# A change to a kernel

A Trainium2 kernel in Tile for eight cores. Each change is traced through the code before it is run; then its result is given, and at the end why.

## The inputs

From the reference program:

~~~python
kernel_name = 'mk_adj_resnorm_d4_adj_r2_ae16e1'
~~~

The reference program's inputs, by name, type and shape, before any split over the cores:

~~~text
x: bfloat16 [16, 512, 128]
adj: bfloat16 [512, 512]
L0_gnn_alpha_train: bfloat16 [512]
L0_gnn_w: bfloat16 [128, 128]
L0_gnn_d: bfloat16 [128]
L0_gnn_fc_in_w: bfloat16 [128, 128]
L0_gnn_fc_in_b: bfloat16 [128]
L1_gnn_W1: bfloat16 [256, 128]
L1_gnn_b1: bfloat16 [256]
L1_gnn_g1: bfloat16 [256]
L1_gnn_be1: bfloat16 [256]
L1_gnn_W2: bfloat16 [128, 256]
L1_gnn_b2: bfloat16 [128]
L1_gnn_g2: bfloat16 [128]
L1_gnn_be2: bfloat16 [128]
L2_gnn_W: bfloat16 [128, 384]
L3_gnn_W: bfloat16 [128, 128]
L3_gnn_a: bfloat16 [256, 1]
~~~

## The kernel

This version passes the check below.

~~~python
from math import comb
import concourse.bass as bass
from concourse import mybir
F32 = mybir.dt.float32
BF = mybir.dt.bfloat16
AF = mybir.ActivationFunctionType
ALU = mybir.AluOpType
AX = mybir.AxisListType
ET = mybir.EngineType
GROUPS = [list(range(8))]
DT = 0.125
EPS = 1e-5
def input_shard_spec():
    return {"x": (("core_a", "core_b", "hbm"), None, None)}
def kernel(tc, ins, outs):
    nc = tc.nc
    out = outs[0]
    x, adj = ins["x"], ins["adj"]
    V, S, P, T, D = nc.vector, nc.scalar, nc.gpsimd, nc.tensor, nc.sync
    with (
        tc.tile_pool(name="sb", bufs=1) as sb,
        tc.tile_pool(name="wk", bufs=2) as wk,
        tc.tile_pool(name="ps", bufs=1, space=bass.MemoryType.PSUM) as ps,
    ):
        ms = tc.manual_schedule(engines={ET.PE, ET.Activation, ET.DVE})
        ms.__enter__()
        def bank(tag, shape, dt=F32):
            return ps.tile(shape, dt, name="p" + tag, tag=tag)
        def blk(tile_, t, u):
            return tile_[:, t].rearrange("p (q u) -> p q u", u=4)[:, :, u]
        idf = sb.tile([128, 128], F32, name="idf")
        P.memset(idf[:], 0.0)
        P.affine_select(out=idf[:], in_=idf[:], compare_op=ALU.not_equal, fill=1.0, base=0,
                        pattern=[[-1, 128]], channel_multiplier=1)
        vv = sb.tile([128, 4, 128], BF, name="vv")
        bpad = sb.tile([128, 3, 128], BF, name="bpad")
        ctab = sb.tile([128, 8, 9], F32, name="ctab")
        va = sb.tile([128, 2, 4, 4, 33], BF, name="va")
        wh = sb.tile([128, 2, 4, 129], BF, name="wh")
        P.memset(ctab[:], 0.0)
        for k in range(8):
            for p in range(8 - k):
                P.memset(ctab[:, k, p:p + 1], DT * comb(k + p, k) + (1.0 if k == 0 and p == 0 else 0.0))
            P.memset(ctab[:, k, 8:9], float(comb(8, k)))
        hm = sb.tile([128, 4], BF, name="hm")
        P.memset(hm[:], 0.0)
        for h in range(4):
            P.memset(hm[32 * h:32 * h + 32, h:h + 1], 1.0)
        P.memset(vv[:], 0.0)
        P.memset(vv[:, :, 0:1], 1.0)
        P.memset(bpad[:], 0.0)
        P.memset(va[:, :, :, :, 32:33], 1.0)
        P.memset(wh[:, :, :, 128:129], 1.0)
        A_sb = sb.tile([128, 4, 512], BF, name="A_sb")
        x_sb = sb.tile([128, 2, 4, 128], BF, name="x_sb")
        w_sb = sb.tile([128, 128], BF, name="w_sb")
        fc_sb = sb.tile([128, 128], BF, name="fc_sb")
        al_sb = sb.tile([128, 4], BF, name="al_sb")
        d_sb = sb.tile([128, 1], F32, name="d_sb")
        d_bf = sb.tile([128, 1], BF, name="d_bf")
        fb_sb = sb.tile([128, 1], BF, name="fb_sb")
        W1_sb = sb.tile([128, 2, 128], BF, name="W1_sb")
        W2_sb = sb.tile([128, 256], BF, name="W2_sb")
        gb_bf = sb.tile([128, 6], BF, name="gb_bf")
        qkv_sb = sb.tile([128, 384], BF, name="qkv_sb")
        W3_sb = sb.tile([128, 128], BF, name="W3_sb")
        a3_sb = sb.tile([128, 2], BF, name="a3_sb")
        adjv = adj.rearrange("(p t) j -> p t j", t=4)
        D.dma_start(out=w_sb[:], in_=ins["L0_gnn_w"][:, :])
        S.dma_start(out=al_sb[:], in_=ins["L0_gnn_alpha_train"].rearrange("(p t) -> p t", t=4))
        S.dma_start(out=d_bf[:], in_=ins["L0_gnn_d"].rearrange("(p o) -> p o", o=1))
        D.dma_start(out=A_sb[:, 0:2], in_=adjv[:, 0:2])
        S.dma_start(out=A_sb[:, 2:4], in_=adjv[:, 2:4])
        D.dma_start(out=fc_sb[:], in_=ins["L0_gnn_fc_in_w"][:, :])
        D.dma_start(out=x_sb[:], in_=x.rearrange("b (p t) d -> p b t d", t=4))
        D.dma_start(out=fb_sb[:], in_=ins["L0_gnn_fc_in_b"].rearrange("(p o) -> p o", o=1))
        D.dma_start(out=W1_sb[:], in_=ins["L1_gnn_W1"].rearrange("(f p) d -> p f d", p=128))
        D.dma_start(out=W2_sb[:], in_=ins["L1_gnn_W2"][:, :])
        D.dma_start(out=W3_sb[:], in_=ins["L3_gnn_W"][:, :])
        D.dma_start(out=qkv_sb[:], in_=ins["L2_gnn_W"][:, :])
        D.dma_start(out=gb_bf[:, 0:2], in_=ins["L1_gnn_g1"].rearrange("(f p) -> p f", p=128))
        D.dma_start(out=gb_bf[:, 2:4], in_=ins["L1_gnn_be1"].rearrange("(f p) -> p f", p=128))
        D.dma_start(out=gb_bf[:, 4:5], in_=ins["L1_gnn_g2"].rearrange("(p o) -> p o", o=1))
        D.dma_start(out=gb_bf[:, 5:6], in_=ins["L1_gnn_be2"].rearrange("(p o) -> p o", o=1))
        D.dma_start(out=a3_sb[:], in_=ins["L3_gnn_a"].rearrange("(c p) o -> p (c o)", p=128))
        S.preload_act_table_set("natural_log_exp_and_others")
        def gather(dst, src, pattern="R p f -> S p R f"):
            with tc.collective(replica_groups=GROUPS, shared_outs=[dst], sems=1) as cc:
                inc = cc.remote_dma_broadcast_einops(dst, src, remote_sem=cc.sems[0], repeat=pattern)
                cc.wait_inc(cc.sems[0], inc, acquire=[dst])
        def mm(o, lhsT, rhs, start, stop):
            T.matmul(o, lhsT=lhsT, rhs=rhs, start=start, stop=stop, skip_group_check=True)
        def warm(dst, n, cols=512):
            for _ in range(n):
                T.matmul(dst[:, 0:cols], lhsT=zw[:, 0:128], rhs=zw[:, 0:cols], start=True, stop=True)
        def gather(dst, src, pattern="R p f -> S p R f"):
            with tc.collective(replica_groups=GROUPS, shared_outs=[dst], sems=1) as cc:
                inc = cc.remote_dma_broadcast_einops(dst, src, remote_sem=cc.sems[0], repeat=pattern)
                cc.wait_inc(cc.sems[0], inc, acquire=[dst])
        def mm(o, lhsT, rhs, start, stop):
            T.matmul(o, lhsT=lhsT, rhs=rhs, start=start, stop=stop, skip_group_check=True)
        def warm(dst, n, cols=512):
            for _ in range(n):
                T.matmul(dst[:, 0:cols], lhsT=zw[:, 0:128], rhs=zw[:, 0:cols], start=True, stop=True)
        pid = nc.vector.partition_id()
        zw = sb.tile([128, 512], BF, name="zw")
        V.memset(zw[:], 0.0)
        pwc = bank("A2", [128, 2, 512])
        warm(pwc[:, 0], 6)
        ones = sb.tile([128, 128], BF, name="ones")
        V.memset(ones[:], 1.0)
        eps = sb.tile([128, 1], F32, name="eps")
        V.memset(eps[:], EPS)
        idb = sb.tile([128, 128], BF, name="idb")
        V.tensor_copy(out=idb[:], in_=idf[:])
        F = sb.tile([128, 7, 128], F32, name="F")
        Rb = sb.tile([128, 9, 128], BF, name="Rb")
        cen = Rb[:, 8]
        V.tensor_scalar(out=F[:, 0], in0=idf[:], scalar1=-1.0 / 128, scalar2=None, op0=ALU.add)
        V.tensor_copy(out=cen, in_=F[:, 0])
        i875 = sb.tile([128, 128], F32, name="i875")
        V.tensor_scalar(out=i875[:], in0=idf[:], scalar1=1.0 - DT, scalar2=None, op0=ALU.mult)
        s_c = sb.tile([128, 4], F32, name="s_c")
        ns_c = sb.tile([128, 4], F32, name="ns_c")
        S.activation(out=s_c[:], in_=al_sb[:], func=AF.Exp, scale=-1.0)
        V.tensor_scalar(out=s_c[:], in0=s_c[:], scalar1=1.0, scalar2=2.0 / DT, op0=ALU.add, op1=ALU.mult)
        V.reciprocal(out=s_c[:], in_=s_c[:])
        V.tensor_scalar(out=ns_c[:], in0=s_c[:], scalar1=-1.0, scalar2=None, op0=ALU.mult)
        V.tensor_scalar(out=d_sb[:], in0=d_bf[:], scalar1=0.0, scalar2=1.0, op0=ALU.max, op1=ALU.min)
        wT = sb.tile([128, 128], F32, name="wT")
        wdT = sb.tile([128, 128], F32, name="wdT")
        pw = bank("s0", [128, 128], BF)
        T.transpose(pw[:], w_sb[:], idb[:])
        warm(pwc[:, 0], 2)
        V.tensor_copy(out=wT[:], in_=pw[:])
        V.tensor_scalar(out=wdT[:], in0=pw[:], scalar1=d_sb[:], scalar2=DT, op0=ALU.mult, op1=ALU.mult)
        W1f = sb.tile([128, 128], F32, name="W1f")
        mm(pwc[:, 1, 0:128], wT[:], wdT[:], True, False)
        mm(pwc[:, 1, 0:128], idf[:], i875[:], False, True)
        M_sb = sb.tile([128, 4, 512], BF, name="M_sb")
        MT = sb.tile([128, 4, 512], BF, name="MT")
        AT = sb.tile([128, 4, 512], BF, name="AT")
        pat = bank("A1", [128, 4, 4, 128], BF)
        pm0 = bank("A0", [128, 2, 4, 256], BF)
        pmt = [bank("s0", [128, 4, 128], BF)[:], bank("s1", [128, 4, 128], BF)[:], pm0[:, 0, :, 0:128], pm0[:, 1, :, 0:128]]
        def mscale(t, eng):
            if eng == "v":
                V.tensor_scalar(out=M_sb[:, t], in0=A_sb[:, t], scalar1=s_c[:, t:t + 1], scalar2=None, op0=ALU.mult)
            else:
                S.activation(out=M_sb[:, t], in_=A_sb[:, t], func=AF.Copy, scale=s_c[:, t:t + 1])
        def mdiag(t):
            dg = blk(M_sb, t, t)
            V.scalar_tensor_tensor(out=dg, in0=idb[:], scalar=ns_c[:, t:t + 1], in1=dg, op0=ALU.mult, op1=ALU.add)
        def atr(t):
            for mt in range(4):
                T.transpose(pat[:, t, mt], blk(A_sb, t, mt), idb[:])
        def mtr(t):
            for mt in range(4):
                T.transpose(pmt[t][:, mt], blk(M_sb, t, mt), idb[:])
        def mtev(t, eng):
            eng(out=MT[:, :, t * 128:(t + 1) * 128], in_=pmt[t])
        mscale(3, "s")
        S.copy(out=W1f[:], in_=pwc[:, 1, 0:128])
        for t in range(3):
            mscale(t, "v")
            mdiag(t)
        mdiag(3)
        atr(0)
        mtr(0)
        atr(1)
        mm(pwc[:, 0, 0:128], W1f[:], F[:, 0], True, False)
        mm(pwc[:, 0, 128:256], W1f[:], W1f[:], False, True)
        mtr(1)
        atr(2)
        mtr(2)
        atr(3)
        mtr(3)
        mtev(0, S.copy)
        mtev(1, S.copy)
        S.copy(out=F[:, 1:3], in_=pwc[:, 0, 0:256].rearrange("p (a b) -> p a b", a=2))
        mtev(2, V.tensor_copy)
        mtev(3, V.tensor_copy)
        mtb = sb.tile([128, 4, 64], BF, name="mtb")
        V.tensor_copy(out=mtb[:], in_=MT[:, :, bass.ds(pid * 64, 64)])
        mm(pwc[:, 1, 0:384], F[:, 2], F[:, 0:3], True, True)
        S.copy(out=F[:, 3:6], in_=pwc[:, 1, 0:384].rearrange("p (a b) -> p a b", a=3))
        ck = sb.tile([128, 9], F32, name="ck")
        V.tensor_copy(out=ck[:], in_=ctab[:, bass.ds(pid, 1), :].rearrange("p a c -> p (a c)"))
        cidk = sb.tile([128, 8, 128], BF, name="cidk")
        for p in range(8):
            V.tensor_scalar(out=cidk[:, p], in0=idb[:], scalar1=ck[:, p:p + 1], scalar2=None, op0=ALU.mult)
        c2 = sb.tile([128, 4, 64], BF, name="c2")
        c3 = sb.tile([128, 4, 64], BF, name="c3")
        c2all = sb.tile([128, 8, 256], BF, name="c2all")
        c3all = sb.tile([128, 4, 8, 64], BF, name="c3all")
        xT = sb.tile([128, 2, 4, 128], BF, name="xT")
        def mpow(src, dst, tag):
            pc = bank(tag, [128, 4, 64])
            for mt in range(4):
                for kt in range(4):
                    mm(pc[:, mt], blk(M_sb, kt, mt), src[:, kt], kt == 0, kt == 3)
            V.tensor_copy(out=dst[:], in_=pc[:])
        mpow(mtb, c2, "s0")
        gather(c2all[:], c2[:].rearrange("p a b -> p (a b)"))
        px = bank("s1", [128, 2, 4, 128], BF)
        for b in range(2):
            for t in range(4):
                T.transpose(px[:, b, t], x_sb[:, b, t], idb[:])
        V.tensor_copy(out=xT[:], in_=px[:])
        mm(pwc[:, 0, 0:256], F[:, 5], F[:, 0:2], True, False)
        mm(pwc[:, 0, 256:512], F[:, 5], F[:, 3:5], False, True)
        S.copy(out=F[:, 6], in_=pwc[:, 0, 0:128])
        for p, sl in ((1, 1), (2, 3), (3, 4)):
            V.tensor_copy(out=Rb[:, 8 - p], in_=F[:, sl])
        mpow(c2, c3, "s1")
        gather(c3all[:], c3[:], "R p m c -> S p m R c")
        M2T = c2all[:].rearrange("p r (m c) -> p r m c", m=4)
        M3T = c3all[:].rearrange("p m r c -> p m (r c)")
        mm(pwc[:, 1, 0:128], F[:, 5], F[:, 6], True, True)
        for q in range(4):
            (S.copy if q % 2 else V.tensor_copy)(out=Rb[:, 4 - q], in_=pwc[:, 0, q * 128:(q + 1) * 128])
        V.tensor_copy(out=Rb[:, 0], in_=pwc[:, 1, 0:128])
        fck = sb.tile([128, 128], BF, name="fck")
        fbk = sb.tile([128, 1], BF, name="fbk")
        rsel = sb.tile([128, 128], BF, name="rsel")
        V.tensor_scalar(out=fck[:], in0=fc_sb[:], scalar1=ck[:, 8:9], scalar2=None, op0=ALU.mult)
        V.tensor_scalar(out=fbk[:], in0=fb_sb[:], scalar1=ck[:, 8:9], scalar2=None, op0=ALU.mult)
        V.tensor_copy(out=rsel[:], in_=Rb[:, bass.ds(pid, 1), :].rearrange("p a c -> p (a c)"))
        MxT = sb.tile([128, 2, 4, 128], BF, name="MxT")
        M2xT = sb.tile([128, 2, 4, 128], BF, name="M2xT")
        def mx(b):
            pm = bank("s%d" % b, [128, 512])
            for mt in range(4):
                mm(pm[:], x_sb[:, b, mt], MT[:, mt], mt == 0, mt == 3)
            S.copy(out=MxT[:, b].rearrange("p a b -> p (a b)"), in_=pm[:])
        mx(0)
        pg = bank("A0", [128, 2, 512])
        for p in range(8):
            mm(pg[:, 0, 0:128], cidk[:, p], Rb[:, 8 - p], p == 0, False)
        mm(pg[:, 0, 0:128], fck[:], rsel[:], False, False)
        mm(pg[:, 0, 128:129], rsel[:], fbk[:], False, True)
        mm(pg[:, 1, 0:128], fc_sb[:], cen, True, False)
        mm(pg[:, 1, 128:129], cen, fb_sb[:], False, True)
        gk = sb.tile([128, 130], BF, name="gk")
        g8 = sb.tile([128, 130], BF, name="g8")
        gall = sb.tile([128, 8, 130], BF, name="gall")
        V.tensor_copy(out=gk[:, 0:129], in_=pg[:, 0, 0:129])
        V.memset(gk[:, 129:130], 0.0)
        gather(gall[:], gk[:])
        V.tensor_copy(out=g8[:, 0:129], in_=pg[:, 1, 0:129])
        mx(1)
        for t in range(4):
            S.copy(out=AT[:, :, t * 128:(t + 1) * 128], in_=pat[:, t])
        rsum = sb.tile([128, 4], F32, name="rsum")
        dgs = sb.tile([128, 4], F32, name="dgs")
        junk = sb.tile([128, 4, 128], F32, name="junk")
        for t in range(4):
            V.tensor_reduce(out=rsum[:, t:t + 1], in_=A_sb[:, t], axis=AX.X, op=ALU.add)
            P.tensor_tensor(out=junk[:, t], in0=blk(A_sb, t, t), in1=idf[:], op=ALU.mult)
        V.scalar_tensor_tensor(out=vv[:, :, 1], in0=rsum[:], scalar=-1.0, in1=s_c[:], op0=ALU.add, op1=ALU.mult)
        for b in range(2):
            pm = bank("s%d" % b, [128, 512])
            for mt in range(4):
                mm(pm[:], x_sb[:, b, mt], M2T[:, :, mt], mt == 0, mt == 3)
            if b:
                V.tensor_copy(out=M2xT[:, b].rearrange("p a b -> p (a b)"), in_=pm[:])
            else:
                S.copy(out=M2xT[:, b].rearrange("p a b -> p (a b)"), in_=pm[:])
        pv_ = bank("A0", [128, 2, 512])
        for t in range(4):
            for mt in range(4):
                mm(pv_[:, 0, t:t + 1], MT[:, mt, t * 128:(t + 1) * 128], vv[:, mt, 1:2], mt == 0, mt == 3)
        for mt in range(4):
            for kt in range(4):
                mm(pv_[:, 1, mt:mt + 1], blk(A_sb, kt, mt), ones[:, 0:1], kt == 0, kt == 3)
        V.tensor_copy(out=vv[:, :, 2], in_=pv_[:, 0, 0:4])
        V.tensor_reduce(out=dgs[:], in_=junk[:], axis=AX.X, op=ALU.add)
        V.tensor_tensor(out=dgs[:], in0=rsum[:], in1=dgs[:], op=ALU.subtract)
        dinv = sb.tile([128, 4], F32, name="dinv")
        V.tensor_tensor(out=dinv[:], in0=pv_[:, 1, 0:4], in1=dgs[:], op=ALU.add)
        S.activation(out=dinv[:], in_=dinv[:], func=AF.Ln, bias=1.0)
        S.activation(out=dinv[:], in_=dinv[:], func=AF.Exp, scale=-0.5)
        vT = sb.tile([128, 4, 128], BF, name="vT")
        beta = sb.tile([128, 3, 128], BF, name="beta")
        for i in range(2):
            V.tensor_copy(out=bpad[:, i, 0:3], in_=gall[:, 3 * i:3 * i + 3, 128])
        V.tensor_copy(out=bpad[:, 2, 0:2], in_=gall[:, 6:8, 128])
        V.tensor_copy(out=bpad[:, 2, 2:3], in_=g8[:, 128:129])
        pvt = bank("s0", [128, 7, 128], BF)
        for t in range(4):
            T.transpose(pvt[:, t], vv[:, t], idb[:])
        pqs = {}
        def qpart(i, r, lt, first=False, last=False):
            k = 3 * i + r
            g = g8[:, 0:128] if k == 8 else gall[:, k, 0:128]
            for t in range(4):
                for b in range(2):
                    mm(pqs[i][:, t, b], lt[:, b, t], g, first and b == 0 and t % 2 == 0,
                       last and b == 1 and t % 2 == 1)
        def qbias(i):
            for t in range(4):
                mm(pqs[i][:, t], vT[:, t], beta[:, i].unsqueeze(1).to_broadcast([128, 2, 128]), False, False)
        def m3y(i, Y):
            for t in range(4):
                for mt in range(4):
                    mm(pqs[i][:, t], M3T[:, mt, t * 128:(t + 1) * 128], Y[:, mt], False, mt == 3 and t % 2 == 1)
        def yev(i):
            Y = wk.tile([128, 4, 2, 128], BF, name="Y", tag="Y")
            V.tensor_copy(out=Y[:, 0:2], in_=pqs[i][:, 0:2])
            S.copy(out=Y[:, 2:4], in_=pqs[i][:, 2:4])
            return Y
        pqs[2] = bank("A2", [128, 4, 2, 128])
        qpart(2, 2, M2xT, first=True)
        for i in range(3):
            T.transpose(pvt[:, 4 + i], bpad[:, i], idb[:])
        V.tensor_copy(out=vT[:], in_=pvt[:, 0:4])
        S.copy(out=beta[:], in_=pvt[:, 4:7])
        qpart(2, 0, xT)
        qpart(2, 1, MxT)
        for t in range(4):
            mm(pqs[2][:, t], vT[:, t], beta[:, 2].unsqueeze(1).to_broadcast([128, 2, 128]), False, t % 2 == 1)
        Y = yev(2)
        pqs[1] = bank("A1", [128, 4, 2, 128])
        qpart(1, 0, xT, first=True)
        qpart(1, 1, MxT)
        qbias(1)
        qpart(1, 2, M2xT)
        mkT = sb.tile([128, 4, 512], BF, name="mkT")
        dgd = sb.tile([128, 4, 128], BF, name="dgd")
        for t in range(4):
            V.tensor_scalar(out=dgd[:, t], in0=idb[:], scalar1=dinv[:, t:t + 1], scalar2=None, op0=ALU.mult)
        pdb = bank("s1", [128, 512])
        mm(pdb[:], ones[:], dgd[:], True, True)
        dbc = sb.tile([128, 512], BF, name="dbc")
        S.copy(out=dbc[:], in_=pdb[:])
        m3y(1, Y)
        AhT = sb.tile([128, 4, 512], BF, name="AhT")
        def ahat(mt):
            V.tensor_scalar(out=mkT[:, mt], in0=AT[:, mt], scalar1=0.0, scalar2=None, op0=ALU.not_equal)
            dg = AT[:, mt, mt * 128:(mt + 1) * 128]
            V.tensor_tensor(out=dg, in0=dg, in1=idb[:], op=ALU.add)
            V.scalar_tensor_tensor(out=AhT[:, mt], in0=AT[:, mt], scalar=dinv[:, mt:mt + 1], in1=dbc[:], op0=ALU.mult, op1=ALU.mult)
        ahat(0)
        Y = yev(1)
        pqs[0] = bank("A0", [128, 4, 2, 128])
        qpart(0, 1, MxT, first=True)
        qpart(0, 2, M2xT)
        qpart(0, 0, xT)
        qbias(0)
        for mt in range(1, 4):
            ahat(mt)
        m3y(0, Y)
        z0 = pqs[0]
        nmk = sb.tile([128, 4, 512], BF, name="nmk")
        for mt in range(4):
            P.tensor_scalar(out=nmk[:, mt], in0=mkT[:, mt], scalar1=-1.0, scalar2=1e30, op0=ALU.add, op1=ALU.mult)
        W1T = sb.tile([128, 2, 128], BF, name="W1T")
        W2T = sb.tile([128, 2, 128], BF, name="W2T")
        W3T = sb.tile([128, 128], BF, name="W3T")
        pt = bank("s0", [128, 7, 128], BF)
        for f in range(2):
            T.transpose(pt[:, f], W1_sb[:, f], idb[:])
            T.transpose(pt[:, 2 + f], W2_sb[:, f * 128:(f + 1) * 128], idb[:])
        T.transpose(pt[:, 4], W3_sb[:], idb[:])
        for i in range(2):
            T.transpose(pt[:, 5 + i], qkv_sb[:, i * 128:(i + 1) * 128], idb[:])
        pdum = bank("A1", [128, 512])
        warm(pdum, 12)
        def stats_v(z, rs):
            n = len(z)
            st = wk.tile([128, n, 6], F32, name="lst", tag="lst%d" % n)
            mv = wk.tile([128, n, 2], F32, name="lmv", tag="lmv%d" % n)
            for t in range(n):
                V.bn_stats(out=st[:, t], in_=z[t])
            for t in range(n):
                V.bn_aggr(out=mv[:, t], in_=st[:, t])
            return mv
        def rstd(rs, var, scale=1.0):
            S.activation(out=rs, in_=var, func=AF.Ln, bias=eps[:], scale=scale)
            S.activation(out=rs, in_=rs, func=AF.Exp, scale=-0.5)
        def stats_s(z):
            n = len(z)
            sq = wk.tile([128, n], F32, name="lsq", tag="lsq%d" % n)
            jk = wk.tile([128, n, 128], BF, name="ljk", tag="ljk%d" % n)
            for t in range(n):
                S.activation(out=jk[:, t], in_=z[t], func=AF.Square, accum_out=sq[:, t:t + 1])
            return sq
        x1 = sb.tile([128, 2, 4, 128], BF, name="x1")
        rsA = wk.tile([128, 4], F32, name="rsA", tag="rsA")
        rsB = wk.tile([128, 4], F32, name="rsB", tag="rsB")
        mvA = stats_v([z0[:, t, b] for t in (0, 1) for b in (0, 1)], rsA)
        sqB = stats_s([z0[:, t, b] for t in (2, 3) for b in (0, 1)])
        rstd(rsA[:], mvA[:, :, 1])
        rstd(rsB[:], sqB[:], 1.0 / 128)
        for rs_, t0 in ((rsA, 0), (rsB, 2)):
            V.tensor_tensor(out=x1[:, :, t0:t0 + 2].rearrange("p b t d -> p t b d"), in0=z0[:, t0:t0 + 2],
                            in1=rs_[:].rearrange("p (t b) -> p t b", b=2).unsqueeze(3).to_broadcast([128, 2, 2, 128]), op=ALU.mult)
        S.copy(out=W1T[:], in_=pt[:, 0:2])
        S.copy(out=W2T[:], in_=pt[:, 2:4])
        S.copy(out=W3T[:], in_=pt[:, 4])
        qkT = sb.tile([128, 2, 128], BF, name="qkT")
        S.copy(out=qkT[:], in_=pt[:, 5:7])
        mh = sb.tile([128, 4, 128], BF, name="mh")
        qz = sb.tile([128, 4, 128], BF, name="qz")
        P.tensor_tensor(out=qz[:], in0=qkT[:, 0].unsqueeze(1).to_broadcast([128, 4, 128]), in1=hm[:].unsqueeze(2).to_broadcast([128, 4, 128]), op=ALU.mult)
        gb = sb.tile([128, 6], F32, name="gb")
        aggT = sb.tile([128, 2, 512], BF, name="aggT")
        hps = [bank("A%d" % (f + 1), [128, 2, 512]) for f in range(2)]
        st1 = sb.tile([128, 2, 2, 6], F32, name="st1")
        def agg(b):
            pm = bank("s%d" % b, [128, 512])
            for mt in range(4):
                mm(pm[:], x1[:, b, mt], AhT[:, mt], mt == 0, mt == 3)
            S.copy(out=aggT[:, b], in_=pm[:])
        def hid(b):
            for f in range(2):
                mm(hps[f][:, b], W1T[:, f], aggT[:, b], True, True)
                V.bn_stats(out=st1[:, f, b], in_=hps[f][:, b])
        agg(0)
        agg(1)
        hid(0)
        hid(1)
        st1a = sb.tile([128, 8, 24], F32, name="st1a")
        gather(st1a[:], st1[:].rearrange("p a b c -> p (a b c)"))
        W3e = sb.tile([128, 129], BF, name="W3e")
        wa1 = sb.tile([128, 128], BF, name="wa1")
        pwa = bank("s1", [128, 132])
        mm(pwa[:, 0:128], W3T[:], cen, True, False)
        mm(pwa[:, 128:130], W3T[:], a3_sb[:], False, True)
        V.tensor_copy(out=W3e[:, 0:128], in_=pwa[:, 0:128])
        V.tensor_copy(out=W3e[:, 128:129], in_=pwa[:, 129:130])
        V.tensor_copy(out=wa1[:], in_=pwa[:, 128:129].to_broadcast([128, 128]))
        V.tensor_copy(out=gb[:], in_=gb_bf[:])
        pmh = bank("s0", [128, 4, 128])
        for h in range(4):
            mm(pmh[:, h], qz[:, h], qkT[:, 1], h == 0, h == 3)
        S.copy(out=mh[:], in_=pmh[:])
        pdum = bank("s1", [128, 512])
        warm(pdum, 10)
        mv1 = sb.tile([128, 2, 2], F32, name="mv1")
        st1c = sb.tile([128, 2, 8, 12], F32, name="st1c")
        V.tensor_copy(out=st1c[:].rearrange("p f r c -> p r f c"), in_=st1a[:].rearrange("p r (f c) -> p r f c", f=2))
        for f in range(2):
            V.bn_aggr(out=mv1[:, f], in_=st1c[:, f].rearrange("p r c -> p (r c)"))
        rs1 = sb.tile([128, 2], F32, name="rs1")
        sc1 = sb.tile([128, 2], F32, name="sc1")
        nsh1 = sb.tile([128, 2], F32, name="nsh1")
        sh1 = sb.tile([128, 1], F32, name="sh1")
        rstd(rs1[:], mv1[:, :, 1])
        V.tensor_tensor(out=sc1[:], in0=rs1[:], in1=gb[:, 0:2], op=ALU.mult)
        V.tensor_tensor(out=nsh1[:], in0=sc1[:], in1=mv1[:, :, 0], op=ALU.mult)
        V.tensor_tensor(out=sh1[:], in0=gb[:, 2:3], in1=nsh1[:, 0:1], op=ALU.subtract)
        V.tensor_tensor(out=nsh1[:, 1:2], in0=nsh1[:, 1:2], in1=gb[:, 3:4], op=ALU.subtract)
        h_sb = sb.tile([128, 2, 2, 512], BF, name="h_sb")
        po = bank("A0", [128, 2, 512])
        st2 = sb.tile([128, 2, 6], F32, name="st2")
        oT = sb.tile([128, 2, 512], BF, name="oT")
        for b in range(2):
            S.activation(out=h_sb[:, 0, b], in_=hps[0][:, b], func=AF.Relu, scale=sc1[:, 0:1], bias=sh1[:])
            V.tensor_scalar(out=h_sb[:, 1, b], in0=hps[1][:, b], scalar1=sc1[:, 1:2], scalar2=nsh1[:, 1:2], op0=ALU.mult, op1=ALU.max)
        warm(pdum, 4)
        for b in range(2):
            for f in range(2):
                mm(po[:, b], W2T[:, f], h_sb[:, f, b], f == 0, f == 1)
        for b in range(2):
            V.bn_stats(out=st2[:, b], in_=po[:, b])
            S.copy(out=oT[:, b], in_=po[:, b])
        st2a = sb.tile([128, 8, 12], F32, name="st2a")
        gather(st2a[:], st2[:].rearrange("p a b -> p (a b)"))
        pz = bank("A2", [128, 2, 2, 2, 128])
        for h in range(2):
            for b in range(2):
                mm(pz[:, h, b], idb[:], x1[:, b, 2 * h:2 * h + 2], b == 0, False)
        warm(pdum, 8)
        mv2 = sb.tile([128, 2], F32, name="mv2")
        V.bn_aggr(out=mv2[:], in_=st2a[:].rearrange("p r c -> p (r c)"))
        rs2 = sb.tile([128, 1], F32, name="rs2")
        sc2 = sb.tile([128, 1], F32, name="sc2")
        sh2 = sb.tile([128, 1], F32, name="sh2")
        rstd(rs2[:], mv2[:, 1:2])
        csc = sb.tile([128, 128], BF, name="csc")
        csh = sb.tile([128, 128], BF, name="csh")
        V.tensor_tensor(out=sc2[:], in0=rs2[:], in1=gb[:, 4:5], op=ALU.mult)
        V.tensor_scalar(out=csc[:], in0=cen, scalar1=sc2[:], scalar2=None, op0=ALU.mult)
        V.tensor_tensor(out=sh2[:], in0=sc2[:], in1=mv2[:, 0:1], op=ALU.mult)
        V.tensor_tensor(out=sh2[:], in0=gb[:, 5:6], in1=sh2[:], op=ALU.subtract)
        V.tensor_scalar(out=csh[:], in0=cen, scalar1=sh2[:], scalar2=None, op0=ALU.mult)
        x2 = sb.tile([128, 2, 4, 128], BF, name="x2")
        for b in range(2):
            for h in range(2):
                for t in range(2):
                    mm(pz[:, h, b, t], oT[:, b, (2 * h + t) * 128:(2 * h + t + 1) * 128], csc[:], False, False)
        for h in range(2):
            mm(pz[:, h], ones[:], csh[:].unsqueeze(1).unsqueeze(1).to_broadcast([128, 2, 2, 128]), False, True)
        x2T = sb.tile([128, 2, 4, 128], BF, name="x2T")
        yT = sb.tile([128, 2, 4, 512], BF, name="yT")
        z2 = sb.tile([128, 2, 4, 128], F32, name="z2")
        x3 = sb.tile([128, 2, 4, 128], BF, name="x3")
        x3T = sb.tile([128, 2, 4, 128], BF, name="x3T")
        z3 = sb.tile([128, 2, 4, 128], F32, name="z3")
        x4 = sb.tile([128, 2, 4, 128], BF, name="x4")
        outv = out.rearrange("(r b) (p t) d -> b p r t d", b=2, t=4)
        rs_l = sb.tile([128, 2, 2, 2], F32, name="rs_l")
        pdum = bank("s1", [128, 512])
        warm(pdum, 12)
        for b in range(2):
            mvA = stats_v([pz[:, 0, b, t] for t in range(2)], None)
            sqB = stats_s([pz[:, 1, b, t] for t in range(2)])
            S.activation(out=rs_l[:, 1, b], in_=sqB[:], func=AF.Ln, bias=eps[:], scale=1.0 / 128)
            S.activation(out=rs_l[:, 0, b], in_=mvA[:, :, 1], func=AF.Ln, bias=eps[:])
            S.activation(out=rs_l[:, :, b], in_=rs_l[:, :, b], func=AF.Exp, scale=-0.5)
        def x2_apply(b):
            V.tensor_tensor(out=x2[:, b].rearrange("p (h t) d -> p h t d", h=2), in0=pz[:, :, b],
                            in1=rs_l[:, :, b].unsqueeze(3).to_broadcast([128, 2, 2, 128]), op=ALU.mult)
        px2, pys, pvv = {}, {}, {}
        def x2_tr(b, tag):
            px2[b] = bank(tag, [128, 4, 128], BF)
            for t in range(4):
                T.transpose(px2[b][:, t], x2[:, b, t], idb[:])
        def x2_ev(b):
            V.tensor_copy(out=x2T[:, b], in_=px2[b][:])
        def y_mm(b, hs, tag):
            pm = bank(tag, [128, len(hs), 512])
            for i, h in enumerate(hs):
                mm(pm[:, i], mh[:, h], x2T[:, b], True, True)
                pys[(b, h)] = pm[:, i]
        def y_ev(b, h, eng):
            (S.copy if eng == "s" else V.tensor_copy)(out=yT[:, b, h], in_=pys[(b, h)])
        def v_mm(b, tag):
            pm = pvv[b] = bank(tag, [128, 4, 128])
            for t in range(4):
                mm(pm[:, t], x2T[:, b, t], qkv_sb[:, 256:384], t == 0, t == 3)
        def v_ev(b):
            V.tensor_copy(out=va[:, b, :, :, 0:32], in_=pvv[b][:].rearrange("p t (h e) -> p t h e", h=4))
        chunks = [(b, ih, hp, jp) for b in range(2) for ih in range(2) for hp in range(2) for jp in range(2)]
        LAST = (14, 15)
        pscs, pvs, pexs, PTs = {}, {}, {}, {}
        def scores(n):
            b, ih, hp, jp = chunks[n]
            psc = pscs[n] = bank("A%d" % (n % 2), [128, 2, 2, 256])
            mm(psc[:, 0], idb[:], nmk[:, 2 * jp:2 * jp + 2, ih * 256:(ih + 1) * 256], True, False)
            for j in range(2):
                for h in range(2):
                    mm(psc[:, h, j], x2T[:, b, 2 * jp + j], yT[:, b, 2 * hp + h, ih * 256:(ih + 1) * 256], h == 1 and j == 0, j == 1)
        def exps(n):
            pexs[n] = wk.tile([128, 2, 2, 256], BF, name="pex", tag="pex", bufs=4)
            S.activation(out=pexs[n][:], in_=pscs[n][:], func=AF.Exp, scale=float(1.0 / 32 ** 0.5))
        def masks(n):
            b, ih, hp, jp = chunks[n]
            PTs[n] = pexs[n]
            for j in range(2):
                (P if j and n not in LAST else V).tensor_tensor(out=pexs[n][:, 1, j], in0=pexs[n][:, 1, j], in1=mkT[:, 2 * jp + j, ih * 256:(ih + 1) * 256], op=ALU.mult)
        def pv_mm(n):
            b, ih, hp, jp = chunks[n]
            if hp == 0 and jp == 0:
                pvs[(b, ih)] = bank("s0", [128, 2, 4, 33])
            pv = pvs[(b, ih)]
            for j in range(2):
                for t in range(2):
                    for h in range(2):
                        mm(pv[:, t, 2 * hp + h], PTs[n][:, h, j, t * 128:(t + 1) * 128], va[:, b, 2 * jp + j, 2 * hp + h],
                           hp == 0 and jp == 0 and j == 0 and t == 0 and h == 0, hp == 1 and jp == 1 and j == 1 and t == 1 and h == 1)
        mv2s = {}
        def z2_fin(b, ih):
            pv = pvs[(b, ih)]
            rec = wk.tile([128, 2, 4, 1], F32, name="rec", tag="rec")
            V.reciprocal(out=rec[:], in_=pv[:, :, :, 32:33])
            zs = z2[:, b, 2 * ih:2 * ih + 2]
            V.tensor_tensor(out=zs.rearrange("p t (h e) -> p t h e", h=4), in0=pv[:, :, :, 0:32], in1=rec[:].to_broadcast([128, 2, 4, 32]), op=ALU.mult)
            V.tensor_tensor(out=zs, in0=zs, in1=x2[:, b, 2 * ih:2 * ih + 2], op=ALU.add)
        def z2_stats(b, ih):
            mv2s[(b, ih)] = stats_v([z2[:, b, 2 * ih + t] for t in range(2)], None)
        rs2s = {}
        def z2_rstd(b, ih):
            rs2s[(b, ih)] = wk.tile([128, 2], F32, name="rs2_", tag="rs2_")
            rstd(rs2s[(b, ih)][:], mv2s[(b, ih)][:, :, 1])
        def x3_apply(b, ih):
            mv, rs_ = mv2s[(b, ih)], rs2s[(b, ih)]
            for t in range(2):
                V.tensor_scalar(out=x3[:, b, 2 * ih + t], in0=z2[:, b, 2 * ih + t], scalar1=mv[:, t, 0:1], scalar2=rs_[:, t:t + 1],
                                op0=ALU.subtract, op1=ALU.mult)
        r1 = [sb.tile([128, 512], BF, name="r1_%d" % b) for b in range(2)]
        e2 = sb.tile([128, 2, 4], F32, name="e2")
        f2 = sb.tile([128, 2, 4], F32, name="f2")
        pus, ps1s, pws = {}, {}, {}
        px3 = {}
        def x3_tr(b, ih, tag):
            px3[(b, ih)] = bank(tag, [128, 2, 128], BF)
            for t in range(2):
                T.transpose(px3[(b, ih)][:, t], x3[:, b, 2 * ih + t], idb[:])
        def x3_ev(b, ih):
            V.tensor_copy(out=x3T[:, b, 2 * ih:2 * ih + 2], in_=px3[(b, ih)][:])
        def l3_s1(b, ih, tag):
            ps1s[(b, ih)] = bank(tag, [128, 256])
            mm(ps1s[(b, ih)][:], wa1[:], x3T[:, b, 2 * ih:2 * ih + 2], True, True)
        def l3_r1(b, ih):
            S.activation(out=r1[b][:, ih * 256:(ih + 1) * 256], in_=ps1s[(b, ih)][:], func=AF.Exp, scale=0.8)
        def l3_wh(b, ih, tag):
            pws[(b, ih)] = bank(tag, [128, 2, 129])
            for t in range(2):
                mm(pws[(b, ih)][:, t], x3T[:, b, 2 * ih + t], W3e[:], t == 0, t == 1)
        def l3_ef(b, ih):
            S.activation(out=e2[:, b, 2 * ih:2 * ih + 2], in_=pws[(b, ih)][:, :, 128], func=AF.Exp)
            S.activation(out=f2[:, b, 2 * ih:2 * ih + 2], in_=pws[(b, ih)][:, :, 128], func=AF.Exp, scale=0.2)
        def l3_whev(b, ih, eng):
            (S.copy if eng == "s" else V.tensor_copy)(out=wh[:, b, 2 * ih:2 * ih + 2, 0:128], in_=pws[(b, ih)][:, :, 0:128])
        started = set()
        gms = {}
        def l3_gmv(b, jt, c0, c1):
            gt = wk.tile([128, 512], BF, name="gt", tag="gt", bufs=4)
            gm = gms[(b, jt, c0)] = sb.tile([128, 512], BF, name="gm%d%d%d" % (b, jt, c0))
            V.tensor_scalar(out=gt[:, c0:c1], in0=r1[b][:, c0:c1], scalar1=e2[:, b, jt:jt + 1], scalar2=f2[:, b, jt:jt + 1], op0=ALU.mult, op1=ALU.max)
            V.tensor_tensor(out=gm[:, c0:c1], in0=gt[:, c0:c1], in1=mkT[:, jt, c0:c1], op=ALU.mult)
        def l3_gmp(b, jt, c0, c1, last=False):
            gm = gms[(b, jt, c0)]
            if b not in pus:
                pus[b] = bank("A2", [128, 4, 256])
            for t in range(c0 // 128, c1 // 128):
                first = (b, t // 2) not in started
                started.add((b, t // 2))
                mm(pus[b][:, t, 0:129], gm[:, t * 128:(t + 1) * 128], wh[:, b, jt], first, (last or (b == 1 and jt == 3 and t < 2)) and t % 2 == 1)
        def l3_gm(b, jt, c0, c1, last=False):
            l3_gmv(b, jt, c0, c1)
            l3_gmp(b, jt, c0, c1, last)
        sq3 = {}
        rs3 = {}
        def l3_z(b, ih):
            pu = pus[b]
            rec = wk.tile([128, 2, 1], F32, name="rec3", tag="rec3")
            V.reciprocal(out=rec[:], in_=pu[:, 2 * ih:2 * ih + 2, 128:129])
            for t in range(2):
                V.scalar_tensor_tensor(out=z3[:, b, 2 * ih + t], in0=pu[:, 2 * ih + t, 0:128], scalar=rec[:, t], in1=x3[:, b, 2 * ih + t], op0=ALU.mult, op1=ALU.add)
        def l3_rstd(b, ih):
            rs3[(b, ih)] = wk.tile([128, 2], F32, name="rs3_", tag="rs3_")
            sq = stats_s([z3[:, b, 2 * ih + t] for t in range(2)])
            rstd(rs3[(b, ih)][:], sq[:], 1.0 / 128)
        def l3_out(b, ih):
            s_ = slice(2 * ih, 2 * ih + 2)
            V.tensor_tensor(out=x4[:, b, s_], in0=z3[:, b, s_], in1=rs3[(b, ih)][:].unsqueeze(2).to_broadcast([128, 2, 128]), op=ALU.mult)
            allx = sb.tile([128, 8, 256], BF, name="allx%d%d" % (b, ih))
            gather(allx[:], x4[:, b, s_].rearrange("p a b -> p (a b)"))
            av = allx[:].rearrange("p r (t d) -> p r t d", t=2)
            D.dma_start(out=outv[b, :, 0:4, s_], in_=av[:, 0:4])
            D.dma_start(out=outv[b, :, 4:8, s_], in_=av[:, 4:8])
        def l3_x4(b, ih):
            s_ = slice(2 * ih, 2 * ih + 2)
            V.tensor_tensor(out=x4[:, b, s_], in0=z3[:, b, s_], in1=rs3[(b, ih)][:].unsqueeze(2).to_broadcast([128, 2, 128]), op=ALU.mult)
        def l3_send(b):
            dst = [sb.tile([128, 8, 256], BF, name="allx%d%d" % (b, ih)) for ih in range(2)]
            with tc.collective(replica_groups=GROUPS, shared_outs=[t[:] for t in dst], sems=2) as cc:
                incs = [cc.remote_dma_broadcast_einops(dst[ih][:], x4[:, b, 2 * ih:2 * ih + 2].rearrange("p a b -> p (a b)"),
                                                       remote_sem=cc.sems[ih], repeat="R p f -> S p R f") for ih in range(2)]
                for ih in range(2):
                    cc.wait_inc(cc.sems[ih], incs[ih], acquire=[dst[ih][:]])
            for ih in range(2):
                av = dst[ih][:].rearrange("p r (t d) -> p r t d", t=2)
                D.dma_start(out=outv[b, :, 0:4, 2 * ih:2 * ih + 2], in_=av[:, 0:4])
                (S if b else D).dma_start(out=outv[b, :, 4:8, 2 * ih:2 * ih + 2], in_=av[:, 4:8])
        x2_apply(0)
        x2_tr(0, "s1")
        x2_ev(0)
        x2_apply(1)
        y_mm(0, [0], "s0")
        y_mm(0, [1], "s1")
        y_ev(0, 0, "s")
        y_ev(0, 1, "v")
        scores(0)
        v_mm(0, "s1")
        y_mm(0, [2, 3], "A2")
        x2_tr(1, "s0")
        fa = {
            0: lambda: y_ev(0, 2, "s"),
            2: lambda: y_ev(1, 0, "s"),
            3: lambda: y_ev(1, 2, "s"),
            6: lambda: z2_rstd(0, 0),
            9: lambda: (l3_r1(0, 0), l3_ef(0, 0)),
            10: lambda: z2_rstd(0, 1),
            13: lambda: (l3_r1(0, 1), l3_ef(0, 1)),
            14: lambda: z2_rstd(1, 0),
        }
        fv = {
            0: lambda: (v_ev(0), y_ev(0, 3, "v")),
            1: lambda: x2_ev(1),
            2: lambda: y_ev(1, 1, "v"),
            3: lambda: y_ev(1, 3, "v"),
            4: lambda: v_ev(1),
            5: lambda: (z2_fin(0, 0), z2_stats(0, 0)),
            7: lambda: x3_apply(0, 0),
            8: lambda: x3_ev(0, 0),
            9: lambda: (l3_whev(0, 0, "v"), z2_fin(0, 1), z2_stats(0, 1)),
            11: lambda: x3_apply(0, 1),
            12: lambda: x3_ev(0, 1),
            13: lambda: (l3_whev(0, 1, "v"), z2_fin(1, 0), z2_stats(1, 0)),
            14: lambda: (l3_gmv(0, 0, 0, 512), l3_gmv(0, 1, 0, 512)),
            15: lambda: (x3_apply(1, 0), l3_gmv(0, 2, 0, 512)),
        }
        fp = {
            1: lambda: y_mm(1, [0, 1], "A2"),
            2: lambda: y_mm(1, [2, 3], "A2"),
            3: lambda: v_mm(1, "s1"),
            7: lambda: x3_tr(0, 0, "s1"),
            8: lambda: (l3_s1(0, 0, "A2"), l3_wh(0, 0, "s1")),
            11: lambda: x3_tr(0, 1, "s1"),
            12: lambda: (l3_s1(0, 1, "A2"), l3_wh(0, 1, "s1")),
            15: lambda: (x3_tr(1, 0, "s1"), l3_gmp(0, 0, 0, 512), l3_gmp(0, 1, 0, 512)),
        }
        for n in range(16):
            exps(n)
            if n in fa:
                fa[n]()
            if n < 15:
                scores(n + 1)
            if n in fv:
                fv[n]()
            masks(n)
            if n >= 1:
                pv_mm(n - 1)
            if n in fp:
                fp[n]()
        x3_ev(1, 0)
        l3_gmv(0, 3, 0, 512)
        pv_mm(15)
        l3_s1(1, 0, "A0")
        l3_wh(1, 0, "s1")
        l3_r1(1, 0)
        l3_ef(1, 0)
        l3_whev(1, 0, "s")
        l3_gmp(0, 2, 0, 512)
        l3_gmp(0, 3, 0, 512, True)
        z2_fin(1, 1)
        z2_stats(1, 1)
        z2_rstd(1, 1)
        l3_z(0, 0)
        x3_apply(1, 1)
        x3_tr(1, 1, "A0")
        l3_rstd(0, 0)
        l3_z(0, 1)
        x3_ev(1, 1)
        l3_s1(1, 1, "A1")
        l3_wh(1, 1, "s1")
        l3_r1(1, 1)
        l3_ef(1, 1)
        l3_whev(1, 1, "s")
        l3_rstd(0, 1)
        l3_gm(1, 0, 0, 256)
        l3_gm(1, 1, 0, 256)
        l3_x4(0, 0)
        l3_gm(1, 0, 256, 512)
        l3_gm(1, 1, 256, 512)
        l3_x4(0, 1)
        l3_send(0)
        l3_gm(1, 2, 0, 512)
        l3_gm(1, 3, 0, 512, True)
        for ih in range(2):
            l3_z(1, ih)
            l3_rstd(1, ih)
        for ih in range(2):
            l3_x4(1, ih)
        l3_send(1)
        ms.__exit__(None, None, None)
~~~

## The check

Each version is built for the chip and then run in the instruction-level simulator with its race detector on. The run must end, and the outputs must be finite and agree with the reference within bounds. A version can fail by a data race, a semaphore race, a deadlock, NaN or inf, wrong values, a read of memory that it has not written, or a refusal by the build. The simulator fills memory that was never written with NaN and refuses most reads of bytes that still belong to an earlier tile. Tile gives a tile its slot at its first write; tiles of one tag take their slots in the order in which the code first writes them, while other ready work may be reordered; a deadlock over slots is found when the kernel is built. The race detector takes semaphore waits and drains, with what follows from them, as order. Queue order serves between TensorE's matmuls and transposes, except in the row-tile case below; on another engine it does not order a compute instruction's write after an earlier compute instruction's read, whatever the distance. It also counts as data races, when nothing orders them, two engines on one PSUM bank and 32-partition quadrant, reads included; two matmuls from different row tiles of one tiling mode into one bank and quadrant; and two Pool instructions in which different Q7 cores both read or both write the same 16 partitions, the cores being counted from each operand's start partition. A wait on an engine's compute instruction covers its earlier compute instructions. Most reads of SBUF or PSUM bytes last written under another tensor's name are refused, padding included.

## Change 1, to the kernel above

~~~diff
--- before.py
+++ after.py
@@ -533,7 +533,7 @@
         def v_ev(b):
             V.tensor_copy(out=va[:, b, :, :, 0:32], in_=pvv[b][:].rearrange("p t (h e) -> p t h e", h=4))
         chunks = [(b, ih, hp, jp) for b in range(2) for ih in range(2) for hp in range(2) for jp in range(2)]
-        LAST = (14, 15)
+        LAST = (15,)
         pscs, pvs, pexs, PTs = {}, {}, {}, {}
         def scores(n):
             b, ih, hp, jp = chunks[n]
@@ -553,7 +553,7 @@
         def pv_mm(n):
             b, ih, hp, jp = chunks[n]
             if hp == 0 and jp == 0:
-                pvs[(b, ih)] = bank("s0", [128, 2, 4, 33])
+                pvs[(b, ih)] = bank("s%d" % ih, [128, 2, 4, 33])
             pv = pvs[(b, ih)]
             for j in range(2):
                 for t in range(2):
@@ -590,15 +590,15 @@
                 T.transpose(px3[(b, ih)][:, t], x3[:, b, 2 * ih + t], idb[:])
         def x3_ev(b, ih):
             V.tensor_copy(out=x3T[:, b, 2 * ih:2 * ih + 2], in_=px3[(b, ih)][:])
-        def l3_s1(b, ih, tag):
-            ps1s[(b, ih)] = bank(tag, [128, 256])
-            mm(ps1s[(b, ih)][:], wa1[:], x3T[:, b, 2 * ih:2 * ih + 2], True, True)
-        def l3_r1(b, ih):
-            S.activation(out=r1[b][:, ih * 256:(ih + 1) * 256], in_=ps1s[(b, ih)][:], func=AF.Exp, scale=0.8)
-        def l3_wh(b, ih, tag):
-            pws[(b, ih)] = bank(tag, [128, 2, 129])
+        def l3_mm(b, ih, tag):
+            pm = bank(tag, [128, 2, 512])
+            ps1s[(b, ih)] = pm[:, 0, 0:256]
+            pws[(b, ih)] = pm[:, 1, 0:258].rearrange("p (t c) -> p t c", t=2)
+            mm(ps1s[(b, ih)], wa1[:], x3T[:, b, 2 * ih:2 * ih + 2], True, True)
             for t in range(2):
                 mm(pws[(b, ih)][:, t], x3T[:, b, 2 * ih + t], W3e[:], t == 0, t == 1)
+        def l3_r1(b, ih):
+            S.activation(out=r1[b][:, ih * 256:(ih + 1) * 256], in_=ps1s[(b, ih)], func=AF.Exp, scale=0.8)
         def l3_ef(b, ih):
             S.activation(out=e2[:, b, 2 * ih:2 * ih + 2], in_=pws[(b, ih)][:, :, 128], func=AF.Exp)
             S.activation(out=f2[:, b, 2 * ih:2 * ih + 2], in_=pws[(b, ih)][:, :, 128], func=AF.Exp, scale=0.2)
@@ -606,22 +606,22 @@
             (S.copy if eng == "s" else V.tensor_copy)(out=wh[:, b, 2 * ih:2 * ih + 2, 0:128], in_=pws[(b, ih)][:, :, 0:128])
         started = set()
         gms = {}
-        def l3_gmv(b, jt, c0, c1):
+        def l3_gmv(b, jt, c0, c1, eng=V):
             gt = wk.tile([128, 512], BF, name="gt", tag="gt", bufs=4)
             gm = gms[(b, jt, c0)] = sb.tile([128, 512], BF, name="gm%d%d%d" % (b, jt, c0))
             V.tensor_scalar(out=gt[:, c0:c1], in0=r1[b][:, c0:c1], scalar1=e2[:, b, jt:jt + 1], scalar2=f2[:, b, jt:jt + 1], op0=ALU.mult, op1=ALU.max)
-            V.tensor_tensor(out=gm[:, c0:c1], in0=gt[:, c0:c1], in1=mkT[:, jt, c0:c1], op=ALU.mult)
-        def l3_gmp(b, jt, c0, c1, last=False):
+            eng.tensor_tensor(out=gm[:, c0:c1], in0=gt[:, c0:c1], in1=mkT[:, jt, c0:c1], op=ALU.mult)
+        def l3_gmp(b, jt, c0, c1):
             gm = gms[(b, jt, c0)]
             if b not in pus:
                 pus[b] = bank("A2", [128, 4, 256])
             for t in range(c0 // 128, c1 // 128):
                 first = (b, t // 2) not in started
                 started.add((b, t // 2))
-                mm(pus[b][:, t, 0:129], gm[:, t * 128:(t + 1) * 128], wh[:, b, jt], first, (last or (b == 1 and jt == 3 and t < 2)) and t % 2 == 1)
-        def l3_gm(b, jt, c0, c1, last=False):
-            l3_gmv(b, jt, c0, c1)
-            l3_gmp(b, jt, c0, c1, last)
+                mm(pus[b][:, t, 0:129], gm[:, t * 128:(t + 1) * 128], wh[:, b, jt], first, jt == 3 and t % 2 == 1)
+        def l3_gm(b, jt, c0, c1, eng=V):
+            l3_gmv(b, jt, c0, c1, eng)
+            l3_gmp(b, jt, c0, c1)
         sq3 = {}
         rs3 = {}
         def l3_z(b, ih):
@@ -665,96 +665,106 @@
         y_ev(0, 0, "s")
         y_ev(0, 1, "v")
         scores(0)
+        scores(1)
+        y_mm(0, [2, 3], "A2")
         v_mm(0, "s1")
-        y_mm(0, [2, 3], "A2")
         x2_tr(1, "s0")
         fa = {
             0: lambda: y_ev(0, 2, "s"),
-            2: lambda: y_ev(1, 0, "s"),
-            3: lambda: y_ev(1, 2, "s"),
+            3: lambda: y_ev(1, 0, "s"),
+            5: lambda: y_ev(1, 2, "s"),
             6: lambda: z2_rstd(0, 0),
-            9: lambda: (l3_r1(0, 0), l3_ef(0, 0)),
-            10: lambda: z2_rstd(0, 1),
+            10: lambda: (z2_rstd(0, 1), l3_r1(0, 0), l3_ef(0, 0)),
             13: lambda: (l3_r1(0, 1), l3_ef(0, 1)),
             14: lambda: z2_rstd(1, 0),
         }
         fv = {
-            0: lambda: (v_ev(0), y_ev(0, 3, "v")),
+            0: lambda: (y_ev(0, 3, "v"), v_ev(0)),
             1: lambda: x2_ev(1),
-            2: lambda: y_ev(1, 1, "v"),
-            3: lambda: y_ev(1, 3, "v"),
-            4: lambda: v_ev(1),
-            5: lambda: (z2_fin(0, 0), z2_stats(0, 0)),
+            3: lambda: y_ev(1, 1, "v"),
+            5: lambda: z2_fin(0, 0),
+            6: lambda: y_ev(1, 3, "v"),
             7: lambda: x3_apply(0, 0),
-            8: lambda: x3_ev(0, 0),
-            9: lambda: (l3_whev(0, 0, "v"), z2_fin(0, 1), z2_stats(0, 1)),
-            11: lambda: x3_apply(0, 1),
+            8: lambda: v_ev(1),
+            9: lambda: z2_fin(0, 1),
+            11: lambda: (l3_whev(0, 0, "v"), x3_apply(0, 1)),
             12: lambda: x3_ev(0, 1),
-            13: lambda: (l3_whev(0, 1, "v"), z2_fin(1, 0), z2_stats(1, 0)),
-            14: lambda: (l3_gmv(0, 0, 0, 512), l3_gmv(0, 1, 0, 512)),
-            15: lambda: (x3_apply(1, 0), l3_gmv(0, 2, 0, 512)),
+            13: lambda: z2_fin(1, 0),
+            14: lambda: (l3_whev(0, 1, "v"), l3_gmv(0, 0, 0, 512)),
+            15: lambda: (x3_apply(1, 0), l3_gmv(0, 1, 0, 512)),
+        }
+        fv2 = {
+            5: lambda: z2_stats(0, 0),
+            9: lambda: (z2_stats(0, 1), x3_ev(0, 0)),
+            13: lambda: z2_stats(1, 0),
         }
         fp = {
-            1: lambda: y_mm(1, [0, 1], "A2"),
-            2: lambda: y_mm(1, [2, 3], "A2"),
-            3: lambda: v_mm(1, "s1"),
-            7: lambda: x3_tr(0, 0, "s1"),
-            8: lambda: (l3_s1(0, 0, "A2"), l3_wh(0, 0, "s1")),
-            11: lambda: x3_tr(0, 1, "s1"),
-            12: lambda: (l3_s1(0, 1, "A2"), l3_wh(0, 1, "s1")),
-            15: lambda: (x3_tr(1, 0, "s1"), l3_gmp(0, 0, 0, 512), l3_gmp(0, 1, 0, 512)),
+            2: lambda: y_mm(1, [0, 1], "A2"),
+            4: lambda: y_mm(1, [2, 3], "A2"),
+            7: lambda: v_mm(1, "A2"),
+            8: lambda: x3_tr(0, 0, "A2"),
+            9: lambda: l3_mm(0, 0, "A2"),
+            11: lambda: x3_tr(0, 1, "A2"),
+            12: lambda: l3_mm(0, 1, "A2"),
+            15: lambda: (x3_tr(1, 0, "s0"), l3_gmp(0, 0, 0, 512), l3_gmp(0, 1, 0, 512)),
         }
         for n in range(16):
             exps(n)
             if n in fa:
                 fa[n]()
-            if n < 15:
+            if 0 < n < 15:
                 scores(n + 1)
             if n in fv:
                 fv[n]()
             masks(n)
+            if n in fv2:
+                fv2[n]()
             if n >= 1:
                 pv_mm(n - 1)
             if n in fp:
                 fp[n]()
         x3_ev(1, 0)
-        l3_gmv(0, 3, 0, 512)
         pv_mm(15)
-        l3_s1(1, 0, "A0")
-        l3_wh(1, 0, "s1")
+        l3_gmv(0, 2, 0, 512, P)
+        l3_mm(1, 0, "A0")
         l3_r1(1, 0)
         l3_ef(1, 0)
         l3_whev(1, 0, "s")
-        l3_gmp(0, 2, 0, 512)
-        l3_gmp(0, 3, 0, 512, True)
         z2_fin(1, 1)
         z2_stats(1, 1)
         z2_rstd(1, 1)
-        l3_z(0, 0)
+        l3_gmv(0, 3, 0, 512)
+        l3_gmp(0, 2, 0, 512)
+        l3_gmp(0, 3, 0, 512)
         x3_apply(1, 1)
-        x3_tr(1, 1, "A0")
-        l3_rstd(0, 0)
-        l3_z(0, 1)
+        x3_tr(1, 1, "s0")
+        l3_gm(1, 0, 0, 256)
         x3_ev(1, 1)
-        l3_s1(1, 1, "A1")
-        l3_wh(1, 1, "s1")
+        l3_mm(1, 1, "A1")
         l3_r1(1, 1)
         l3_ef(1, 1)
         l3_whev(1, 1, "s")
+        l3_z(0, 0)
+        l3_rstd(0, 0)
+        l3_gm(1, 1, 0, 256)
+        l3_gm(1, 2, 0, 256)
+        l3_gm(1, 3, 0, 256)
+        l3_gmv(1, 0, 256, 512, P)
+        l3_z(0, 1)
+        l3_z(1, 0)
+        l3_rstd(1, 0)
         l3_rstd(0, 1)
-        l3_gm(1, 0, 0, 256)
-        l3_gm(1, 1, 0, 256)
         l3_x4(0, 0)
-        l3_gm(1, 0, 256, 512)
-        l3_gm(1, 1, 256, 512)
+        l3_gmv(1, 1, 256, 512, P)
+        l3_gmv(1, 2, 256, 512)
+        l3_gmv(1, 3, 256, 512)
+        for jt in range(4):
+            l3_gmp(1, jt, 256, 512)
         l3_x4(0, 1)
         l3_send(0)
-        l3_gm(1, 2, 0, 512)
-        l3_gm(1, 3, 0, 512, True)
-        for ih in range(2):
-            l3_z(1, ih)
-            l3_rstd(1, ih)
-        for ih in range(2):
-            l3_x4(1, ih)
+        l3_x4(1, 0)
+        l3_z(1, 1)
+        l3_rstd(1, 1)
+        l3_x4(1, 1)
         l3_send(1)
         ms.__exit__(None, None, None)
~~~

### Trace

1. The diff, hunk by hunk.
 - `LAST = (15,)`: chunk 14's j=1 mask moves to Pool.
 - `pv_mm`: tag becomes `"s%d" % ih`, so ih=1 accumulates in s1.
 - `l3_s1` and `l3_wh` merge into `l3_mm`, one tile `[128, 2, 512]` of two banks under tag A0, A1 or A2; `ps1s` becomes an AP.
 - `l3_gmv` and `l3_gm` gain `eng`; `l3_gmp` takes its stop from `jt == 3`.
 - Prologue: `scores(1)` moves ahead; `y_mm(0, [2, 3], "A2")` precedes `v_mm`.
 - Tables `fa`, `fv`, `fp` are retimed and `fv2` is new; tags of `v_mm(1)`, `x3_tr` and `l3_mm` move to A2 or s0.
 - Tail: reordered; batch 1's column work is cut into halves, some on Pool, and `l3_gm(1, 0, 0, 256)` now stands before `l3_z(0, 0)` and `l3_z(0, 1)`.

2. PSUM slots. The pool has `bufs=1`. A0, A1 and A2 are 2 banks each, s0 and s1 one each: 8 banks, the whole of PSUM. So each tag has one slot, and a new tile's first write waits for the last reader of the tag's previous tile. `ms = tc.manual_schedule(engines={ET.PE, ET.Activation, ET.DVE})` names the three engines whose streams are taken here in written order.

3. Prologue. `x2_tr(0, "s1")` is read by `x2_ev(0)` before `y_mm(0, [1], "s1")`. `scores(0)` and `scores(1)` are chunks (0,0,0,0) and (0,0,0,1), hp=0, so they need yT heads 0 and 1, written by `y_ev(0, 0, "s")` and `y_ev(0, 1, "v")` above. A1 last held `hps[0]`, read out long before. `y_mm(0, [2, 3], "A2")` follows `pz`, whose last reader is `x2_apply(1)`, written earlier. `v_mm(0, "s1")` follows `y_ev(0, 1)`, and `x2_tr(1, "s0")` follows `y_ev(0, 0)`. No wait points forward.

4. First trips. n=0: exps(0), `y_ev(0, 2)`, `y_ev(0, 3)`, `v_ev(0)`. n=1: `scores(2)` (hp=1) needs heads 2 and 3, both evacuated at n=0; A0 is freed by exps(0). `x2_ev(1)` precedes `pv_mm(0)`, which takes s0. n=2: `y_mm(1, [0, 1], "A2")` needs the evacuations of n=0. n=3: `y_ev(1, 0)` and `y_ev(1, 1)`. n=4: `y_mm(1, [2, 3], "A2")` follows them. All in order.

5. Middle trips.
 - n=5: `z2_fin(0, 0)` reads s0, completed by `pv_mm(3)` at n=4; `pv_mm(4)` opens s1, last read by `v_ev(0)`.
 - n=7: `v_mm(1, "A2")` needs `y_ev(1, 2)` (n=5) and `y_ev(1, 3)` (n=6).
 - n=8: `v_ev(1)`, then `x3_tr(0, 0, "A2")`.
 - n=9: `z2_fin(0, 1)` reads s1, closed by `pv_mm(7)` at n=8. `x3_ev(0, 0)` in `fv2` precedes `l3_mm(0, 0, "A2")`. `pv_mm(8)` opens s0 after `z2_fin(0, 0)` and reads va[1], written at n=8.
 - n=10 and 11: `l3_r1`, `l3_ef` and `l3_whev` free A2 before `x3_tr(0, 1, "A2")`.
 These close.

6. Last trips. n=12: `x3_ev(0, 1)`, then `l3_mm(0, 1, "A2")`. n=13: `z2_fin(1, 0)` reads s0, closed at n=12; `pv_mm(12)` opens s1 after `z2_fin(0, 1)`. n=14: `l3_whev(0, 1)` completes A2's reads. n=15: `x3_tr(1, 0, "s0")` follows `z2_fin(1, 0)`, and `l3_gmp(0, 0, 0, 512)` makes `pus[0]` in A2, shape `[128, 4, 256]` fp32, 4096 bytes, both banks. The loop closes.

7. `l3_mm` flags. `pm[:, 0, 0:256]` and `pm[:, 1, 0:258]` lie in different 2 KiB banks; per the Trainium skill on PSUM, a start clears bits only in its own bank and quadrants, so the two groups do not disturb each other. In `l3_gmp`, `started` is keyed by (b, t // 2), one start per bank: t=0 and t=2. The stop at `jt == 3`, t odd, falls last in each bank, since jt runs to 3 last for each half.

8. Pool operands. `P.tensor_tensor` over `gt`, `mkT` and `gm` is bf16 in SBUF only, so the rule that GpSimd cannot reach PSUM is met. The names `gm10256` and `gm100` are distinct tiles, each written before its matmul reads its columns.

9. The tail's A2. When is `pus[1]` first written, and who must have read `pus[0]`? PE order in the tail: pv_mm(15), l3_mm(1,0) in A0, gmp(0,2), gmp(0,3), `x3_tr(1, 1, "s0")`, then from `l3_gm(1, 0, 0, 256)` the call `l3_gmp(1, 0, 0, 256)`, then `l3_mm(1, 1, "A1")`. In that gmp `b not in pus` holds for b=1, so `pus[b] = bank("A2", ...)` makes a new tile. Its first matmul waits until `pus[0]` is released, and the readers of `pus[0]` are `l3_z(0, 0)` and `l3_z(0, 1)`, on DVE.

10. Can DVE reach `l3_z(0, 1)`? Its order from there is: gmv(1,0,0,256), `x3_ev(1, 1)`, `l3_z(0, 0)`, `l3_gmv(1, 1, 0, 256)`, `l3_gmv(1, 2, 0, 256)`, `l3_gmv(1, 3, 0, 256)`, the `gt` half of `l3_gmv(1, 0, 256, 512, P)`, and only then `l3_z(0, 1)`. `x3_ev(1, 1)` needs `x3_tr(1, 1)`, ahead of the stalled matmul, so it runs. `l3_z(0, 0)` needs gmp(0,3), also ahead. gmv(1,1) needs `e2[:, 1, 1]`, which `l3_ef(1, 0)` wrote as columns 0 and 1. gmv(1,2) reads `e2[:, 1, 2]` and `f2[:, 1, 2]`, which only `l3_ef(1, 1)` writes (columns 2 and 3).

11. Can `l3_ef(1, 1)` run? It reads `pws[(1, 1)]`, made by `l3_mm(1, 1, "A1")`, which PE issues after `l3_gmp(1, 0, 0, 256)`. A1 itself is free, as exps(15) has read `scores(15)`. But PE stands at gmp(1,0). The ring is therefore: PE gmp(1,0) waits on DVE `l3_z(0, 1)`; DVE is held at gmv(1,2) for ACT `l3_ef(1, 1)`; ACT waits on PE `l3_mm(1, 1)`, behind gmp(1,0).

12. Could anything break the ring? A second A2 slot would, but `bufs=1` and all 8 banks are taken. In the old text `l3_z(0, 0)` and `l3_z(0, 1)` both preceded `l3_gm(1, 0, 0, 256)`, so the wait pointed backwards; the new order reverses exactly that. TensorE's reorder window pulls only LDWEIGHTS ahead, and the Trainium skill has matmuls start and complete in program order, so hardware does not lift `l3_mm(1, 1)` past it.

13. Remaining places. The Pool gms are ordered by tile dependencies, the four `gt` buffers recycle in order, and the `l3_x4` and `l3_send` lines after the ring keep their data producers. No other fault is found.

14. Weighing. The only fault found is the slot ring over A2 among PE, DVE and ACT. It holds on every schedule that keeps the written order of those three engines, and it would be met when the build allocates the slot for `pus[1]`, before any value is computed. The forecast is a deadlock.

Verdict before the run: it deadlocks (chance of passing: 4 in 100).

### Result

The version deadlocked.

~~~text
concourse.bass_interp.DeadlockException: Deadlock detected!
Tile pA2_1383 (needed by I-1384, InstMatmult from kernel.py::101) is waiting for a slot of tag 'A2' of pool 'ps' (bufs=1); all of that tag's slots are held by pA2_1319.
If the tiles on a line above must be live at the same time, raise bufs= for their tag or give some of them another tag.
Core 0, ins I-1385, InstMatmult from kernel.py::101 deadlocked waiting for instruction I-1384, InstMatmult from kernel.py::101 to start in instruction I-1385
Core 0, ins I-1388, InstMatmult from kernel.py::101 deadlocked waiting for instruction I-1385, InstMatmult from kernel.py::101 to start in instruction I-1388
Core 0, ins I-1391, InstActivation from kernel.py::601 deadlocked waiting for instruction I-1389, InstMatmult from kernel.py::101 to complete in instruction I-1391
Core 0, ins I-1391, InstActivation from kernel.py::601 deadlocked waiting for instruction I-1388, InstMatmult from kernel.py::101 to complete in instruction I-1391
Core 0, ins I-1392, InstActivation from kernel.py::603 deadlocked waiting for instruction I-1389, InstMatmult from kernel.py::101 to complete in instruction I-1392
Core 0, ins I-1392, InstActivation from kernel.py::603 deadlocked waiting for instruction I-1390, InstMa
~~~

## Trying a fix

Steps 9 to 11 found this ring: pA2_1383 is `pus[1]`, I-1384 its first matmul, pA2_1319 `pus[0]`; I-1385 and I-1388 queue behind, and I-1391 and I-1392 are ACT's reads. The message is cut. Only `l3_gmp(1, 0, 0, 256)` must follow `l3_mm(1, 1, "A1")`.

~~~diff
--- before.py
+++ after.py
@@ -739,7 +739,8 @@
         x3_apply(1, 1)
         x3_tr(1, 1, "s0")
-        l3_gm(1, 0, 0, 256)
+        l3_gmv(1, 0, 0, 256)
         x3_ev(1, 1)
         l3_mm(1, 1, "A1")
+        l3_gmp(1, 0, 0, 256)
         l3_r1(1, 1)
         l3_ef(1, 1)
~~~

`l3_mm(1, 1, "A1")` now runs before the A2 wait, so `l3_ef(1, 1)` feeds DVE's masks and DVE reaches `l3_z(0, 1)`. PE then opens `pus[1]`. Each bank keeps its start at jt 0 and stop at jt 3. The third `rs3_` tile waits for `l3_x4(0, 0)`, which DVE reaches without it. The remaining risk is a race or wrong value in the retimed tail that the deadlock hid. Chance of passing: 87 in 100.

The patched version passed the check.

The pass confirms the ring and shows no second fault behind it; the patched version was not run on a chip. The patch cures the fault for the check, giving up only the place of `l3_gmp(1, 0, 0, 256)` ahead of `l3_mm(1, 1, "A1")`. "Only `l3_gmp(1, 0, 0, 256)` must follow" is too strong: by the code, moving `l3_z(0, 0)` and `l3_z(0, 1)` ahead of `l3_gm(1, 0, 0, 256)` would also open the ring.

## Why change 1 failed

The deciding rule comes from the code and the message: a tag with one slot gives a new tile its slot only after the old tile's last reader, and PE, ACT and DVE keep their written order. The earlier version put `l3_z(0, 0)` and `l3_z(0, 1)` before `l3_gm(1, 0, 0, 256)`, so the wait for A2 pointed backwards.

On a chip. The build stops while the instructions are being ordered, so no program exists and nothing reaches a chip.

The trace in hindsight. Steps 9 to 11 decided it and hold. Recounted: five tags of 2, 2, 2, 1 and 1 banks make 8; `[128, 4, 256]` in fp32 is 4096 bytes per partition, two banks; `l3_ef(1, 1)` writes columns 2 and 3. The question in step 12, whether anything breaks the ring, is settled by the slot holder that the message names. Its remark on TensorE's reorder window was not needed, since the order is fixed in the build. Step 13's close of the remaining places is brief, but the patched version passed with only one `l3_gmp` call moved.

To carry over. When a change reorders the tail of a manually scheduled kernel, check for each tag, with one slot or more, that the last use of the tile whose slot a new tile takes does not stand behind work that needs, directly or through other engines, an instruction queued after the new tile's first write.
